# A change to a kernel

A Trainium2 kernel in raw Bass. Each change is traced through the code before it is run; then its result is given, and at the end why.

## The inputs

From the reference program:

~~~python
kernel_name = 'mk_sandwich_d1_jaxref_r4_7a4c79'
_drawn_inputs = setup_inputs
def setup_inputs(seed: int=0):
    np.random.seed(seed)
    _w = jnp.asarray
    def _L0_attn_setup():
        import jax, jax.numpy as jnp
        import numpy as np
        B, N, D = (8, 256, 256)
        H = 16
        HD = D // H
        key = jax.random.key(seed)
        ks = jax.random.split(key, 5)
        s = 0.02
        return {'x': jax.random.normal(ks[0], (B, N, D), dtype=jnp.float32), 'w_attn': jax.random.normal(ks[1], (D, 3 * D), dtype=jnp.float32) * s, 'b_attn': jnp.zeros((3 * D,), dtype=jnp.float32), 'w_proj': jax.random.normal(ks[2], (D, D), dtype=jnp.float32) * s, 'b_proj': jnp.zeros((D,), dtype=jnp.float32)}
    _L0_attn_in = _L0_attn_setup()
    def _L0_ffn_setup():
        import jax, jax.numpy as jnp
        import numpy as np
        D_IN, D_HID = (256, 1024)
        def _ternary(key, shape):
            return jax.random.randint(key, shape, -1, 2).astype(jnp.float32)
        def _tlin(x, w, s):
            return jnp.einsum('bsi,oi->bso', x, w) * s
        key = jax.random.key(seed)
        ks = jax.random.split(key, 12)
        inv = lambda fan: 1.0 / np.sqrt(fan).astype(np.float32)
        return {'x': jax.random.normal(ks[0], (4, 512, D_IN), dtype=jnp.float32), 'w1_w': _ternary(ks[1], (D_HID, D_IN)), 'w1_s': jax.random.uniform(ks[2], (D_HID,), dtype=jnp.float32) * inv(D_IN), 'w2_w': _ternary(ks[3], (D_HID, D_IN)), 'w2_s': jax.random.uniform(ks[4], (D_HID,), dtype=jnp.float32) * inv(D_IN), 'h1_w': _ternary(ks[5], (D_HID, D_HID)), 'h1_s': jax.random.uniform(ks[6], (D_HID,), dtype=jnp.float32) * inv(D_HID), 'h2_w': _ternary(ks[7], (D_HID, D_HID)), 'h2_s': jax.random.uniform(ks[8], (D_HID,), dtype=jnp.float32) * inv(D_HID), 'w3_w': _ternary(ks[9], (D_IN, D_HID)), 'w3_s': jax.random.uniform(ks[10], (D_IN,), dtype=jnp.float32) * inv(D_HID)}
    _L0_ffn_in = _L0_ffn_setup()
    _d = {'L0_attn_x': _L0_attn_in['x'], 'L0_attn_w_attn': _L0_attn_in['w_attn'], 'L0_attn_b_attn': _L0_attn_in['b_attn'], 'L0_attn_w_proj': _L0_attn_in['w_proj'], 'L0_attn_b_proj': _L0_attn_in['b_proj'], 'L0_ffn_w1_w': _L0_ffn_in['w1_w'], 'L0_ffn_w1_s': _L0_ffn_in['w1_s'], 'L0_ffn_w2_w': _L0_ffn_in['w2_w'], 'L0_ffn_w2_s': _L0_ffn_in['w2_s'], 'L0_ffn_h1_w': _L0_ffn_in['h1_w'], 'L0_ffn_h1_s': _L0_ffn_in['h1_s'], 'L0_ffn_h2_w': _L0_ffn_in['h2_w'], 'L0_ffn_h2_s': _L0_ffn_in['h2_s'], 'L0_ffn_w3_w': _L0_ffn_in['w3_w'], 'L0_ffn_w3_s': _L0_ffn_in['w3_s']}
    _x0 = _d['L0_attn_x']
    _d['L0_attn_x'] = jax.random.normal(jax.random.fold_in(jax.random.key(seed), 1), (1, 4096, 256), dtype=_x0.dtype)
    del _x0
    return _d
def setup_inputs(seed=0):
    import zlib
    import numpy as np
    out = dict(_drawn_inputs(seed))
    spreads = {'L0_attn_b_attn': (0.0, 0.1), 'L0_attn_b_proj': (0.0, 0.1)}
    factors = {}
    for name, (base, spread) in spreads.items():
        noise = np.random.default_rng([zlib.crc32(name.encode()), seed]).standard_normal(out[name].shape)
        drawn = base * np.exp(spread * noise) if base else spread * noise
        out[name] = jnp.asarray(drawn.astype(out[name].dtype))
    for name, factor in factors.items():
        out[name] = (out[name] * factor).astype(out[name].dtype)
    return out
~~~

## The kernel

This version passes the check below. Parts that the changes do not touch are left out, as marked.

~~~python
from contextlib import ExitStack
import concourse.bass as bass
from concourse import mybir
F32 = mybir.dt.float32
BF = mybir.dt.bfloat16
FR = mybir.dt.float32r
I32 = mybir.dt.int32
ALU = mybir.AluOpType
ACT = mybir.ActivationFunctionType
AX = mybir.AxisListType
T = 4096
D = 256
H = 16
HD = 16
F = 1024
CW = 512
NC = T // CW
GH = 4
NG = H // GH
SLOTS = 4
PBN = 8
STB = [0, 1, 2]
MXB = [3, 4, 5]
OUB = [6, 7]
MARGIN = 3
NEG = -1.0e30
EPS = 1e-5
KPART = [0, 0, 1, 0, 2, 1]
QPART = [0, 1, 0, 2, 0, 1]
ROWS = 96
# ... lines 31 to 34 left out
class Program:
# ... lines 36 to 38 left out
    def put(self, engine, make, wait=(), inc=None, general=False):
        wait = [w for w in wait if w is not None]
        step = None
        if inc is not None:
            step = 16 if engine == "sync" or isinstance(make, Dma) else 1
            inc.n += step
        self.queues[engine].append((make, wait, inc, step, general))
        return (inc, inc.n) if inc is not None else None
    def branch(self, flag, ready):
# ... lines 48 to 63 left out
    def emit(self, e, queue, reached):
        for make, wait, inc, step, _ in queue:
            for sem, value in wait:
                if reached.get(id(sem), 0) < value:
# ... lines 68 to 70 left out
            if inc is not None:
                ins.then_inc(inc.handle, step)
class Dma:
    def __init__(self, dst, src):
        self.dst, self.src = (a.bitcast(F32) if a.dtype == FR else a for a in (dst, src))
    def __call__(self, e):
        return e.dma_start(self.dst, self.src)
def build(nc, x, w_attn, b_attn, b_qk, w_proj, b_proj, w1t, w1_s, w2t, w2_s, h1t, h1_s, h2t, h2_s,
          w3t, w3_s, ident, out):
    scr = nc.dram_tensor("qk_parts", (3, 2 * D, T), BF, kind="Internal").ap()
    mscr = nc.dram_tensor("row_max", (NG * NC, 3, GH * CW), BF, kind="Internal").ap()
    oscr = nc.dram_tensor("attn_out", (D, T), F32, kind="Internal").ap()
    dscr = nc.dram_tensor("attn_den", (H, T), F32, kind="Internal").ap()
    ctx = ExitStack()
    with ctx:
        def sb(name, shape, dt=F32):
            return ctx.enter_context(nc.sbuf_tensor(name, shape, dt))
        def sem(name):
            return Count(ctx.enter_context(nc.semaphore(name)))
        base = -(-nc.sbuf_base // 32) * 32
        sb("area", [128, 18432 + 16384 + 8192 + 8704])
        def at(name, first, n, dt=F32):
            return nc.alloc_sbuf_tensor_at(name, [128, n], dt, offset=base + 4 * first)
        A0, A1, A2, A3 = 0, 18432, 18432 + 16384, 18432 + 16384 + 8192
        r4 = at("r4", A0, 18432)
        r1 = at("r1", A1, 16384)
        r2 = at("r2", A2, 8192)
        V = at("V", A3, 8704)[:, :].rearrange("p (t h d) -> p t h d", t=T // 128, h=H)
        wres = at("wres", A0, 14336, FR)
        tail = at("tail", A0 + 14336, 3072)
# ... lines 101 to 110 left out
        flag = sb("flag", [1, 1])
        idf = sb("idf", [128, 128])
        idb = sb("idb", [128, 128], BF)
        mask_q = sb("mask_q", [128, 128], BF)
        mask_k = sb("mask_k", [128, 128], BF)
        wa = r2[:, 4096:5632].rearrange("p (k n) -> p k n", k=2)
        ba = sb("ba", [128, 4])
        bv = sb("bv", [128, D])
        stats = sb("stats", [128, 4, 6])
        mv = sb("mv", [128, 4, 2])
        ve = sb("ve", [128, 4])
        rstd = sb("rstd", [128, 4])
        half = sb("half", [128, 4])
# ... lines 124 to 127 left out
        ps = ctx.enter_context(nc.psum_tensor("ps", [128, 8, 512], F32))
        KS = r1[:, :].bitcast(BF).rearrange("p (b h t) -> p b h t", b=2, h=GH)
        QS = r2[:, 0:4096].bitcast(BF).rearrange("p (s h t) -> p s h t", s=SLOTS, h=GH)
        PB = r2[:, 4096:8192].rearrange("p (n t) -> p n t", n=PBN)
        P = Program()
        put = P.put
# ... lines 134 to 136 left out
        t_id = put("sync", Dma(idf[:, :], ident), inc=s_id)
# ... lines 138 to 140 left out
        t_w = put("sync", Dma(bv[:, :], b_attn[2 * D:3 * D].rearrange("(a n) -> a n", a=1)
                              .to_broadcast([128, D])), inc=s_w)
# ... lines 143 to 148 left out
        t_c = put("vector", lambda e: e.tensor_copy(idb[:, :], idf[:, :]), [t_id], s_c)
# ... lines 150 to 158 left out
        s_st = sem("s_st")
        s_pw = sem("s_pw")
        def norm_scale(tiles, ready):
            for i, a in enumerate(tiles):
                t = put("vector", lambda e, i=i, a=a: e.bn_stats(stats[:, i, :], a), ready, s_st)
            for i in range(4):
                t1 = put("vector", lambda e, i=i: e.bn_aggr(mv[:, i, :], stats[:, i, :]), [t], s_st)
            t2 = put("vector", lambda e: e.tensor_scalar(ve[:, :], mv[:, :, 0:2].rearrange(
                "p i c -> p c i")[:, 1, :], EPS, None, ALU.add), [t1], s_st)
            return put("gpsimd", lambda e: e.tensor_tensor(rstd[:, :], ve[:, :], half[:, :],
                       ALU.pow), [t2], s_pw)
        def cut(buf):
            o = buf * 9216
            v = r4[:, o:o + 9216]
            return dict(
                X=v[:, 0:1024].rearrange("p (i d) -> p i d", i=4),
                XT=v[:, 1024:2048].rearrange("p (k t) -> p k t", k=2),
                T0=v[:, 2048:4096].rearrange("p (f t) -> p f t", f=4),
                R=v[:, 4096:6144].rearrange("p (f t) -> p f t", f=4),
                TP=[v[:, 6144 + 1024 * i:7168 + 1024 * i].bitcast(BF)
                    .rearrange("p (f t) -> p f t", f=4) for i in range(3)])
        bufs = [cut(0), cut(1)]
        s_x = [sem("s_x0"), sem("s_x1")]
        s_xn = sem("s_xn")
        s_tr = sem("s_tr")
        s_xt = sem("s_xt")
        s_qk = sem("s_qk")
        s_t0 = sem("s_t0")
        s_pt = sem("s_pt")
        s_v = sem("s_v")
        s_ve = sem("s_ve")
        s_scr = sem("s_scr")
        s_ksl = [sem(f"s_k{g}") for g in range(NG)]
        s_ql = [sem(f"s_q{s}") for s in range(SLOTS)]
        xn_done, parts_done, scr_done, xt_done, t_pv = {}, {}, {}, {}, {}
        bank_free = [t_c] * 8
        scr_sems = [sem("s_scr0"), sem("s_scr1")]
        xload = {}
        def load_x(c):
            b = bufs[c % 2]
            xload[c] = put("sync", Dma(b["X"], x[c * CW:(c + 1) * CW, :].rearrange(
                "(i p) d -> p i d", p=128)), [xn_free.get(c - 2)], s_x[c % 2])
        xn_free = {}
        def load_k(g, c, wait):
            last = None
            for i in range(6):
                last = put("sync", Dma(
                    KS[16 * i:16 * i + 16, g % 2, :, c * CW:(c + 1) * CW],
                    scr[KPART[i], D + 64 * g:D + 64 * g + 64, c * CW:(c + 1) * CW].rearrange(
                        "(h d) t -> d h t", d=HD)), wait, s_ksl[g])
            return last
        kload = {}
        load_x(0)
        load_x(1)
        for c in range(NC):
            b = bufs[c % 2]
            t_r = norm_scale([b["X"][:, i, :] for i in range(4)], [xload[c]])
            for i in range(4):
                t_xn = put("vector", lambda e, b=b, i=i: e.tensor_scalar(
                    b["X"][:, i, :], b["X"][:, i, :], mv[:, i, 0:1], rstd[:, i:i + 1],
                    ALU.subtract, ALU.mult), [t_r], s_xn)
            for k in range(2):
                for i in range(4):
                    t_tr = put("tensor", lambda e, b=b, k=k, i=i: e.transpose(
                        ps[:, k, 128 * i:128 * i + 128], b["X"][:, i, 128 * k:128 * k + 128],
                        idf[:, :]), [t_xn, bank_free[k], t_id], s_tr)
            xn_free[c] = t_tr
            for k in range(2):
                t_xt = put("scalar", lambda e, b=b, k=k: e.copy(b["XT"][:, k, :], ps[:, k, :]),
                           [t_tr, t_pv.get(c - 2)], s_xt)
                bank_free[k] = t_xt
            if c + 2 < NC:
                load_x(c + 2)
            for f in range(4):
                for k in range(2):
                    t_qk = put("tensor", lambda e, b=b, f=f, k=k: e.matmul(
                        ps[:, 2 + f % 2, :], wa[:, k, 128 * f:128 * f + 128], b["XT"][:, k, :],
                        start=(k == 0), stop=(k == 1)), [t_xt, t_w, bank_free[2 + f % 2]],
                        s_qk if k else None)
                t_t0 = put("scalar", lambda e, b=b, f=f: e.activation(
                    b["T0"][:, f, :], ps[:, 2 + f % 2, :], ACT.Identity, bias=ba[:, f:f + 1]),
                    [t_qk, parts_done.get(c - 2)], s_t0)
                bank_free[2 + f % 2] = t_t0
                put("vector", lambda e, b=b, f=f: e.tensor_copy(
                    b["TP"][0][:, f, :], b["T0"][:, f, :]), [t_t0, scr_done.get(c - 2)], s_pt)
            for i in range(4):
                for k in range(2):
                    t_v = put("tensor", lambda e, b=b, i=i, k=k: e.matmul(
                        ps[:, 4 + i % 2, 0:D], b["XT"][:, k, 128 * i:128 * i + 128],
                        wa[:, k, 2 * D:3 * D], start=(k == 0), stop=(k == 1)),
                        [bank_free[4 + i % 2]], s_v if k else None)
                bank_free[4 + i % 2] = put("vector", lambda e, c=c, i=i: e.tensor_tensor(
                    V[:, 4 * c + i, :, 0:HD], ps[:, 4 + i % 2, 0:D].rearrange(
                        "p (h d) -> p h d", h=H), bv[:, :].rearrange("p (h d) -> p h d", h=H),
                    ALU.add), [t_v, t_w], s_ve)
            t_pv[c] = t_v
            t_a = (s_pt, s_pt.n)
            for f in range(4):
                t_b = put("vector", lambda e, b=b, f=f: e.tensor_tensor(
                    b["R"][:, f, :], b["T0"][:, f, :], b["TP"][0][:, f, :], ALU.subtract),
                    [t_a], s_pt)
            for f in range(4):
                t_d = put("vector", lambda e, b=b, f=f: e.tensor_copy(
                    b["TP"][1][:, f, :], b["R"][:, f, :]), [t_b], s_pt)
            for f in range(4):
                parts_done[c] = put("vector", lambda e, b=b, f=f: e.tensor_tensor(
                    b["TP"][2][:, f, :], b["R"][:, f, :], b["TP"][1][:, f, :], ALU.subtract),
                    [t_d], s_pt)
            for i in range(3):
                scr_done[c] = put("sync", Dma(
                    scr[i].rearrange("(f p) t -> p f t", p=128)[:, :, c * CW:(c + 1) * CW],
                    b["TP"][i]), [t_a, parts_done[c]], scr_sems[c % 2])
            kload[0, c] = (0, [scr_done[c]])
        for g in range(2):
            for c in range(NC):
                t_k = load_k(g, c, [scr_done[c]])
            kload[g] = t_k
        units = []
        for g in range(NG):
            order = range(NC) if g % 2 == 0 else range(NC - 1, -1, -1)
            units += [(g, c) for c in order]
        s_ap = sem("s_ap")
        s_mx = sem("s_mx")
        s_mt = sem("s_mt")
# ... lines 283 to 287 left out
        s_pv = sem("s_pv")
        s_oc = sem("s_oc")
        s_os = [sem("s_os0"), sem("s_os1")]
        OB = tail[:, 1024:2048].rearrange("p (b t) -> p b t", b=2)
        qload, mload, st_done, os_done = {}, {}, {}, {}
        ms_done, mw_done = {}, {}
        ap_free = [bank_free[b] for b in MXB]
        st_free = [bank_free[b] for b in STB]
        pb_free = [None] * PBN
        o_free = [t_c, t_c]
        npiece = 0
        scr_all = [scr_done[NC - 2], scr_done[NC - 1]]
        def load_q(u):
            g, c = units[u]
            s = u % SLOTS
            for i in range(6):
                qload[u] = put("sync", Dma(
                    QS[16 * i:16 * i + 16, s, :, :],
                    scr[QPART[i], 64 * g:64 * g + 64, c * CW:(c + 1) * CW].rearrange(
                        "(h d) t -> d h t", d=HD)), [*scr_all, st_done.get(u - SLOTS)], s_ql[s])
        def piece(u, h, qt, k):
            nonlocal npiece
            g, c = units[u]
            b = npiece % len(MXB)
            npiece += 1
            n = CW if k < c else 128 * (qt + 1)
            bank = ps[:, MXB[b], :]
            lhs = QS[0:ROWS, u % SLOTS, h, 128 * qt:128 * qt + 128]
            rhs = KS[0:ROWS, g % 2, h, CW * k:CW * k + n]
            diag = k == c
            t = put("tensor", lambda e: e.matmul(bank[:, 0:n], lhs, rhs, start=True,
                    stop=not diag), [ap_free[b], qload[u], kload[g], *scr_all],
                    None if diag else s_ap)
            if diag:
                t = put("tensor", lambda e: e.matmul(bank[:, n - 128:n], idb[:, :], mask_q[:, :],
                        start=False, stop=True), [t_mask, t_c], s_ap)
            dst = mp[:, u % 2, 4 * h + qt, k:k + 1]
            ap_free[b] = put("vector", lambda e: e.tensor_reduce(dst, bank[:, 0:n], AX.X, ALU.max),
                             [t], s_mx)
        def row_max(u):
            nonlocal npiece
            g, c = units[u]
            b = npiece % len(MXB)
            npiece += 1
            bank = ps[:, MXB[b], :]
            t = put("vector", lambda e: e.tensor_reduce(mm[:, :], mp[:, u % 2, :, 0:c + 1], AX.X,
                    ALU.max), [(s_mx, s_mx.n), (s_mt, s_mt.n)], s_ms)
            t = put("tensor", lambda e: e.transpose(bank[0:16, 0:128], mm[:, :], idf[:, :]),
                    [t, ap_free[b]], s_mt)
            t = put("vector", lambda e: e.tensor_scalar(m1[:, 0, :], bank[0:16, 0:128], -1.0, None,
                    ALU.mult), [t, mw_done.get(u - 1)], s_ms)
            t = put("vector", lambda e: e.scalar_tensor_tensor(
                out=mr[:, :], in0=bank[0:16, 0:128], scalar=-1.0, in1=m1[:, 0, :], op0=ALU.mult,
                op1=ALU.subtract), [t], s_ms)
            ap_free[b] = t
            t = put("vector", lambda e: e.tensor_copy(m1[:, 1, :], mr[:, :]), [t], s_ms)
            t = put("vector", lambda e: e.tensor_tensor(m1[:, 2, :], mr[:, :], m1[:, 1, :],
                    ALU.subtract), [t], s_ms)
            mw_done[u] = put("sync", Dma(mscr[u].rearrange("i (p q) -> p i q", q=128), m1[:, :, :]),
                             [t], s_mw[u % 2])
            s = u % SLOTS
            mload[u] = put("sync", Dma(QS[ROWS:ROWS + 3, s, :, :].rearrange("i h t -> i (h t)"),
                           mscr[u]), [mw_done[u], st_done.get(u - SLOTS)], s_mr[s])
        nst = 0
        def scores(u, kt, h):
            nonlocal nst
            g, c = units[u]
            off = 128 * max(0, kt - 4 * c)
            b = nst % len(STB)
            pb = nst % PBN
            nst += 1
            bank = ps[:, STB[b], :]
            diag = kt >= 4 * c
            lhs = KS[0:ROWS + 3, g % 2, h, 128 * kt:128 * kt + 128]
            rhs = QS[0:ROWS + 3, u % SLOTS, h, off:CW]
            t = put("tensor", lambda e: e.matmul(bank[:, off:CW], lhs, rhs, start=True,
                    stop=not diag), [st_free[b], mload[u], qload[u], kload[g]],
                    None if diag else s_sT)
            if diag:
                t = put("tensor", lambda e: e.matmul(bank[:, off:off + 128], idb[:, :],
                        mask_k[:, :], start=False, stop=True), [t_mask], s_sT)
            st_done[u] = t
            st_free[b] = put("scalar", lambda e: e.activation(PB[:, pb, off:CW], bank[:, off:CW],
                             ACT.Exp, scale=HD ** -0.5), [t, pb_free[pb]], s_ex)
            return st_free[b], pb
        def values(u, kt, done):
            g, c = units[u]
            off = 128 * max(0, kt - 4 * c)
            o = ps[:, OUB[u % 2], :]
            for h in range(GH):
                ex, pb = done[h]
                t = put("tensor", lambda e, h=h, pb=pb: e.matmul(
                    o[32 * h:32 * h + HD + 1, off:CW], V[:, kt, GH * g + h, :],
                    PB[:, pb, off:CW], start=(kt == 0), stop=(kt == 4 * c + 3),
                    tile_position=(0, 32 * h)), [done[-1][0], o_free[u % 2]],
                    s_pv if h == 3 else None)
            for ex, pb in done:
                pb_free[pb] = t
            return t
        def flush(u, t):
            g, c = units[u]
            ob = OB[:, u % 2, :]
            t = put("scalar", lambda e: e.copy(ob, ps[:, OUB[u % 2], :]),
                    [t, *os_done.get(u - 2, [])], s_oc)
            o_free[u % 2] = t
            for h in range(GH):
                put("sync", Dma(oscr[16 * (GH * g + h):16 * (GH * g + h) + 16,
                                     c * CW:(c + 1) * CW], ob[32 * h:32 * h + 16, :]),
                    [t], s_os[u % 2])
                z = put("sync", Dma(dscr[GH * g + h:GH * g + h + 1, c * CW:(c + 1) * CW],
                                    ob[32 * h + 16:32 * h + 17, :]), [t], s_os[u % 2])
            os_done[u] = [z]
        def row_max_pieces():
            for u, (g, c) in enumerate(units):
                for h in range(GH):
                    for qt in range(4):
                        for k in range(c + 1):
                            piece(u, h, qt, k)
                            if (h, qt, k) == (GH - 1, 3, c):
                                row_max(u)
                            yield
# ... lines 409 to 413 left out
        WP = tail[:, 0:512].rearrange("p (k n) -> p k n", k=2)
        S1 = tail[:, 512:520]
        S2 = tail[:, 520:528]
        G1 = tail[:, 528:536]
        G2 = tail[:, 536:544]
        STG = [tail[:, 2048 + 512 * i:2560 + 512 * i] for i in range(2)]
        LO = wst[:, 0:512]
        HI = wst[:, 512:1024]
        h2hi = nc.dram_tensor("h2_hi", (F, F), F32, kind="Internal").ap()
        lows = {n: nc.dram_tensor(f"low_{n}", shape, F32, kind="Internal").ap()
# ... lines 424 to 429 left out
        s_wd = sem("s_wd")
        s_we = sem("s_we")
        s_wl = sem("s_wl")
        free4 = [*scr_all, parts_done[NC - 1], (s_tr, s_tr.n), t_pv[NC - 1]]
        def split_weights():
            n = 0
            abs_done, lo_out, hi_out = {}, None, None
            put("sync", Dma(WP, w_proj.rearrange("(k p) n -> p k n", p=128)), free4, s_wl)
            for dst, src in ((S1, w1_s), (S2, w2_s), (G1, h1_s), (G2, h2_s)):
                put("sync", Dma(dst, src), free4, s_wl)
            for name, src, res in (("w1", w1t, W1), ("w2", w2t, W2), ("h1", h1t, H1),
                                   ("h2", h2t, None), ("w3", w3t, W3)):
                K, N = src.shape
                kk, nn = max(1, 512 // N), min(512, N)
                for k in range(0, K // 128, kk):
                    for j in range(0, N, nn):
                        def part(a):
                            return a.rearrange("(k p) n -> p k n", p=128)[:, k:k + kk, j:j + nn]
                        def flat(a):
                            return a.rearrange("p (k n) -> p k n", k=kk)
                        stage = STG[n % 2]
                        hi = flat(HI) if res is None else res[:, k:k + kk, j:j + nn]
                        t = put("sync", Dma(flat(stage), part(src)),
                                [*free4, abs_done.get(n - 2)], s_wx[n % 2])
                        yield
                        th = put("scalar", lambda e, hi=hi, st=stage: e.copy(hi, flat(st)),
                                 [t, *free4, hi_out if res is None else None], s_wh)
                        yield
                        tl = put("gpsimd", lambda e, hi=hi, st=stage: e.tensor_tensor(
                            flat(LO), flat(st), hi, ALU.subtract), [th, lo_out, (s_wa, s_wa.n)], s_wb)
                        lo_out = put("sync", Dma(part(lows[name]), flat(LO)), [tl], s_wd)
                        if res is None:
                            hi_out = put("sync", Dma(part(h2hi), flat(HI)), [th], s_we)
                        yield
                        abs_done[n] = put("scalar", lambda e, n=n, st=stage: e.activation(
                            st, LO, ACT.Abs, accum_out=acc[:, n:n + 1]), [tl], s_wa)
                        n += 1
                        yield
            self_done.extend([abs_done[n - 1], lo_out, hi_out])
# ... lines 469 to 471 left out
        begin = [sum(length[:u]) for u in range(len(units))]
        def wanted(t):
            return sum(4 * n * min(max((t - (b - n - MARGIN)) / n, 0), 1)
                       for b, n in zip(begin, length))
        for u in range(min(SLOTS, len(units))):
            load_q(u)
        pieces = row_max_pieces()
        queued = step = 0
        late = None
        for u in range(len(units)):
            if u and u + SLOTS - 1 < len(units):
                load_q(u + SLOTS - 1)
            if u % NC == 0 and 2 <= u // NC + 1 < NG:
                for c in range(NC):
                    kload[u // NC + 1] = load_k(u // NC + 1, c, [st_done[u - 1], *scr_all])
            for kt in range(length[u]):
                while queued < wanted(step):
                    next(pieces, None)
                    queued += 1
                goal = wanted(step + 1)
                done = []
                for h in range(GH):
                    done.append(scores(u, kt, h))
                    while queued < goal - (3 - h) * (goal - wanted(step)) / 4:
                        next(pieces, None)
                        queued += 1
                if late is not None:
                    t_last = values(*late)
                    if late[1] == length[late[0]] - 1:
                        flush(late[0], t_last)
                late = (u, kt, done)
                step += 1
                if step > 24 and step % 2:
                    next(split, None)
        for _ in split:
            pass
# ... lines 508 to 510 left out
        attn = [*os_done[u_last - 1], *os_done[u_last]]
        pe_end = t_last
        XX = [late3[:, 1024 * b:1024 + 1024 * b].rearrange("p (i d) -> p i d", i=4)
              for b in range(2)]
        YY = late3[:, 2048:3072].rearrange("p (i d) -> p i d", i=4)
        OT = late3[:, 3072:4096].rearrange("p (k t) -> p k t", k=2)
        ZZ = late3[:, 3072:4096].rearrange("p (i d) -> p i d", i=4)
        BP = late3[:, 4096:4352]
        S3 = late3[:, 4352:4608]
        DN = tail[:, 1024:2048].rearrange("p (k t) -> p k t", k=2)
        SG = [tail[:, 2048 + 512 * b:2560 + 512 * b] for b in range(2)]
        XT = [[xtr[:, 2048 * b + 1024 * i:2048 * b + 1024 * i + 1024].rearrange(
            "p (k t) -> p k t", k=2) for i in range(2)] for b in range(2)]
        HA = [har[:, 4096 * i:4096 * i + 4096].rearrange("p (k t) -> p k t", k=8) for i in range(2)]
        HB = [hbr[:, 4096 * i:4096 * i + 4096].rearrange("p (k t) -> p k t", k=8) for i in range(2)]
        WL = wlr[:, :]
        for dst, src in ((BP, b_proj), (S3, w3_s)):
# ... lines 528 to 551 left out
        s_in = [sem("s_in0"), sem("s_in1")]
# ... lines 553 to 565 left out
        s_out = [sem("s_o0"), sem("s_o1")]
        last_exp = (s_ex, s_ex.n)
        fin = (s_oc, s_oc.n)
        bank = {b: [last_exp, fin, *ap_free, pe_end] for b in range(8)}
        on_done, pj_done, y_free, t3_done, l1_done, out_done = {}, {}, {}, {}, {}, {}
        ot_free = [pe_end]
        in_done = {}
        def load_in(c):
            for k in range(2):
# ... lines 575 to 577 left out
                for h in range(8):
                    put("sync", Dma(DN[16 * h:16 * h + 16, k, :],
                                    dscr[8 * k + h:8 * k + h + 1, c * CW:(c + 1) * CW]
                                    .to_broadcast([16, CW])), [on_done.get(c - 1)], s_in[c % 2])
            in_done[c] = put("sync", Dma(XX[c % 2], x[c * CW:(c + 1) * CW, :].rearrange(
                "(i p) d -> p i d", p=128)), [out_done.get(c - 2)], s_in[c % 2])
        def front_a(c):
            X, Y = XX[c % 2], YY
            t = put("vector", lambda e: e.reciprocal(DN, DN), [in_done[c]], s_on)
            on_done[c] = t = put("vector", lambda e: e.tensor_tensor(OT, OT, DN, ALU.mult), [t], s_on)
            for i in range(4):
                b = 4 + i % 2
                for k in range(2):
                    tp = put("tensor", lambda e, b=b, i=i, k=k: e.matmul(
                        ps[:, b, 0:D], OT[:, k, 128 * i:128 * i + 128], WP[:, k, :],
                        start=(k == 0), stop=(k == 1)), [t, t_wl, *bank[b]], s_pj if k else None)
                ty = put("vector", lambda e, b=b, i=i: e.tensor_tensor(
                    Y[:, i, :], ps[:, b, 0:D], BP, ALU.add), [tp, t3_done.get(c - 1)], s_y)
                bank[b] = [ty]
            pj_done[c] = tp
            tr = norm_scale([Y[:, i, :] for i in range(4)], [ty])
            for i in range(4):
                t = put("vector", lambda e, i=i: e.tensor_scalar(
                    Y[:, i, :], Y[:, i, :], mv[:, i, 0:1], rstd[:, i:i + 1], ALU.subtract,
                    ALU.mult), [tr], s_y)
            t = put("vector", lambda e: e.tensor_tensor(X, X, Y, ALU.add), [t], s_x1)
            tr = norm_scale([X[:, i, :] for i in range(4)], [t])
            for i in range(4):
                t = put("vector", lambda e, i=i: e.tensor_scalar(
                    Y[:, i, :], X[:, i, :], mv[:, i, 0:1], rstd[:, i:i + 1], ALU.subtract,
                    ALU.mult), [tr], s_y)
            y_free[c] = t
# ... lines 610 to 628 left out
        def product(name, W, m, src, nk, wait):
# ... lines 630 to 634 left out
            for k in range(nk):
                put("tensor", lambda e, k=k: e.matmul(ps[:, b, :], W[:, k, ms], src[0][:, k, :],
                    start=(k == 0), stop=False), [*wait(k), *bank[b]])
                tw = put("tensor", lambda e, k=k: e.matmul(ps[:, b, :], low[:, k, :],
                         src[0][:, k, :], start=False, stop=False), [tl],
# ... lines 640 to 643 left out
            return b, t
        def two_parts(a, dst, m, wait):
            th = put("vector", lambda e: e.tensor_copy(dst[0][:, m, :], a), wait, s_sp)
            return put("vector", lambda e: e.tensor_tensor(dst[1][:, m, :], a, dst[0][:, m, :],
                       ALU.subtract), [th], s_sp)
        nsg = 0
        def layer1(c):
# ... lines 651 to 667 left out
            return done
        def layer(name, W, S, src, dst, ready, free, s):
            nonlocal nsg
            done = []
# ... lines 672 to 681 left out
        def layer4(c, ready):
            X = XX[c % 2]
# ... lines 684 to 748 left out
def kernel(**inputs):
# ... lines 750 to 753 left out
    def a(name):
        return np.asarray(inputs[name])
# ... lines 756 to 771 left out
    args = [nc.dram_tensor(k, v.shape, mb.dt.from_np(v.dtype), kind="ExternalInput").ap()
            for k, v in arrays.items()]
    out = nc.dram_tensor("out_0", (T, D), F32, kind="ExternalOutput").ap()
# ... lines 775 to 778 left out
~~~

## The check

Each version is built for the chip and then run in the instruction-level simulator with its race detector on. The run must end, and the outputs must be finite and agree with the reference within bounds. A version can fail by a data race, a semaphore race, a deadlock, NaN or inf, wrong values, a read of memory that it has not written, or a refusal by the build. The simulator fills memory that was never written with NaN and refuses most reads of bytes that still belong to an earlier tile. The race detector takes semaphore waits and drains, with what follows from them, as order. Queue order serves between TensorE's matmuls and transposes, except in the row-tile case below; on another engine it does not order a compute instruction's write after an earlier compute instruction's read, whatever the distance. It also counts as data races, when nothing orders them, two engines on one PSUM bank and 32-partition quadrant, reads included; two matmuls from different row tiles of one tiling mode into one bank and quadrant; and two Pool instructions in which different Q7 cores both read or both write the same 16 partitions, the cores being counted from each operand's start partition. A wait on an engine's compute instruction covers its earlier compute instructions. Most reads of SBUF or PSUM bytes last written under another tensor's name are refused, padding included.

## Change 1, to the kernel above

~~~diff
--- before.py
+++ after.py
@@ -22,6 +22,7 @@
 STB = [0, 1, 2]
 MXB = [3, 4, 5]
 OUB = [6, 7]
+PAHEAD = 2
 MARGIN = 3
 NEG = -1.0e30
 EPS = 1e-5
@@ -113,7 +114,7 @@
         idb = sb("idb", [128, 128], BF)
         mask_q = sb("mask_q", [128, 128], BF)
         mask_k = sb("mask_k", [128, 128], BF)
-        wa = r2[:, 4096:5632].rearrange("p (k n) -> p k n", k=2)
+        wa = r4[:, 16384:17920].rearrange("p (k n) -> p k n", k=2)
         ba = sb("ba", [128, 4])
         bv = sb("bv", [128, D])
         stats = sb("stats", [128, 4, 6])
@@ -168,16 +169,15 @@
             return put("gpsimd", lambda e: e.tensor_tensor(rstd[:, :], ve[:, :], half[:, :],
                        ALU.pow), [t2], s_pw)
         def cut(buf):
-            o = buf * 9216
-            v = r4[:, o:o + 9216]
+            v = r4[:, 7168 * buf:7168 * buf + 7168]
             return dict(
                 X=v[:, 0:1024].rearrange("p (i d) -> p i d", i=4),
                 XT=v[:, 1024:2048].rearrange("p (k t) -> p k t", k=2),
                 T0=v[:, 2048:4096].rearrange("p (f t) -> p f t", f=4),
-                R=v[:, 4096:6144].rearrange("p (f t) -> p f t", f=4),
-                TP=[v[:, 6144 + 1024 * i:7168 + 1024 * i].bitcast(BF)
+                TP=[v[:, 4096 + 1024 * i:5120 + 1024 * i].bitcast(BF)
                     .rearrange("p (f t) -> p f t", f=4) for i in range(3)])
         bufs = [cut(0), cut(1)]
+        RR = r4[:, 14336:16384].rearrange("p (f t) -> p f t", f=4)
         s_x = [sem("s_x0"), sem("s_x1")]
         s_xn = sem("s_xn")
         s_tr = sem("s_tr")
@@ -187,92 +187,134 @@
         s_pt = sem("s_pt")
         s_v = sem("s_v")
         s_ve = sem("s_ve")
-        s_scr = sem("s_scr")
         s_ksl = [sem(f"s_k{g}") for g in range(NG)]
         s_ql = [sem(f"s_q{s}") for s in range(SLOTS)]
-        xn_done, parts_done, scr_done, xt_done, t_pv = {}, {}, {}, {}, {}
-        bank_free = [t_c] * 8
+        parts_done, scr_done, t_pv, v_done, xn_free, xt_done = {}, {}, {}, {}, {}, {}
         scr_sems = [sem("s_scr0"), sem("s_scr1")]
-        xload = {}
+        xload, kload = {}, {}
+        ring_free = [t_c] * len(MXB)
+        taken = 0
+        def take():
+            nonlocal taken
+            r = taken % len(MXB)
+            taken += 1
+            return r, ps[:, MXB[r], :]
         def load_x(c):
             b = bufs[c % 2]
             xload[c] = put("sync", Dma(b["X"], x[c * CW:(c + 1) * CW, :].rearrange(
                 "(i p) d -> p i d", p=128)), [xn_free.get(c - 2)], s_x[c % 2])
-        xn_free = {}
         def load_k(g, c, wait):
-            last = None
             for i in range(6):
-                last = put("sync", Dma(
+                kload[g, c] = put("sync", Dma(
                     KS[16 * i:16 * i + 16, g % 2, :, c * CW:(c + 1) * CW],
                     scr[KPART[i], D + 64 * g:D + 64 * g + 64, c * CW:(c + 1) * CW].rearrange(
                         "(h d) t -> d h t", d=HD)), wait, s_ksl[g])
-            return last
-        kload = {}
-        load_x(0)
-        load_x(1)
-        for c in range(NC):
+        def turned_input(c):
             b = bufs[c % 2]
-            t_r = norm_scale([b["X"][:, i, :] for i in range(4)], [xload[c]])
             for i in range(4):
-                t_xn = put("vector", lambda e, b=b, i=i: e.tensor_scalar(
+                t = put("vector", lambda e, i=i: e.bn_stats(stats[:, i, :], b["X"][:, i, :]),
+                        [xload[c]], s_st)
+                yield
+            for i in range(4):
+                t1 = put("vector", lambda e, i=i: e.bn_aggr(mv[:, i, :], stats[:, i, :]), [t], s_st)
+            yield
+            t2 = put("vector", lambda e: e.tensor_scalar(ve[:, :], mv[:, :, 0:2].rearrange(
+                "p i c -> p c i")[:, 1, :], EPS, None, ALU.add), [t1], s_st)
+            t_r = put("gpsimd", lambda e: e.tensor_tensor(rstd[:, :], ve[:, :], half[:, :],
+                      ALU.pow), [t2], s_pw)
+            for _ in range(3):
+                yield
+            for i in range(4):
+                t_xn = put("vector", lambda e, i=i: e.tensor_scalar(
                     b["X"][:, i, :], b["X"][:, i, :], mv[:, i, 0:1], rstd[:, i:i + 1],
                     ALU.subtract, ALU.mult), [t_r], s_xn)
+                yield
             for k in range(2):
+                r, bank = take()
                 for i in range(4):
-                    t_tr = put("tensor", lambda e, b=b, k=k, i=i: e.transpose(
-                        ps[:, k, 128 * i:128 * i + 128], b["X"][:, i, 128 * k:128 * k + 128],
-                        idf[:, :]), [t_xn, bank_free[k], t_id], s_tr)
+                    t_tr = put("tensor", lambda e, k=k, i=i, bank=bank: e.transpose(
+                        bank[:, 128 * i:128 * i + 128], b["X"][:, i, 128 * k:128 * k + 128],
+                        idf[:, :]), [t_xn, ring_free[r], t_id], s_tr)
+                xt_done[c] = ring_free[r] = put("scalar", lambda e, k=k, bank=bank: e.copy(
+                    b["XT"][:, k, :], bank), [t_tr, t_pv.get(c - 2)], s_xt)
+                yield
             xn_free[c] = t_tr
-            for k in range(2):
-                t_xt = put("scalar", lambda e, b=b, k=k: e.copy(b["XT"][:, k, :], ps[:, k, :]),
-                           [t_tr, t_pv.get(c - 2)], s_xt)
-                bank_free[k] = t_xt
             if c + 2 < NC:
                 load_x(c + 2)
-            for f in range(4):
-                for k in range(2):
-                    t_qk = put("tensor", lambda e, b=b, f=f, k=k: e.matmul(
-                        ps[:, 2 + f % 2, :], wa[:, k, 128 * f:128 * f + 128], b["XT"][:, k, :],
-                        start=(k == 0), stop=(k == 1)), [t_xt, t_w, bank_free[2 + f % 2]],
-                        s_qk if k else None)
-                t_t0 = put("scalar", lambda e, b=b, f=f: e.activation(
-                    b["T0"][:, f, :], ps[:, 2 + f % 2, :], ACT.Identity, bias=ba[:, f:f + 1]),
-                    [t_qk, parts_done.get(c - 2)], s_t0)
-                bank_free[2 + f % 2] = t_t0
-                put("vector", lambda e, b=b, f=f: e.tensor_copy(
-                    b["TP"][0][:, f, :], b["T0"][:, f, :]), [t_t0, scr_done.get(c - 2)], s_pt)
-            for i in range(4):
-                for k in range(2):
-                    t_v = put("tensor", lambda e, b=b, i=i, k=k: e.matmul(
-                        ps[:, 4 + i % 2, 0:D], b["XT"][:, k, 128 * i:128 * i + 128],
-                        wa[:, k, 2 * D:3 * D], start=(k == 0), stop=(k == 1)),
-                        [bank_free[4 + i % 2]], s_v if k else None)
-                bank_free[4 + i % 2] = put("vector", lambda e, c=c, i=i: e.tensor_tensor(
-                    V[:, 4 * c + i, :, 0:HD], ps[:, 4 + i % 2, 0:D].rearrange(
-                        "p (h d) -> p h d", h=H), bv[:, :].rearrange("p (h d) -> p h d", h=H),
-                    ALU.add), [t_v, t_w], s_ve)
-            t_pv[c] = t_v
-            t_a = (s_pt, s_pt.n)
-            for f in range(4):
-                t_b = put("vector", lambda e, b=b, f=f: e.tensor_tensor(
-                    b["R"][:, f, :], b["T0"][:, f, :], b["TP"][0][:, f, :], ALU.subtract),
-                    [t_a], s_pt)
-            for f in range(4):
-                t_d = put("vector", lambda e, b=b, f=f: e.tensor_copy(
-                    b["TP"][1][:, f, :], b["R"][:, f, :]), [t_b], s_pt)
-            for f in range(4):
-                parts_done[c] = put("vector", lambda e, b=b, f=f: e.tensor_tensor(
-                    b["TP"][2][:, f, :], b["R"][:, f, :], b["TP"][1][:, f, :], ALU.subtract),
-                    [t_d], s_pt)
+        def projections(c):
+            b = bufs[c % 2]
+            t0, t1, t2, t3 = {}, {}, {}, {}
+            for n in range(8):
+                if n < 4:
+                    r, bank = take()
+                    for k in range(2):
+                        t = put("tensor", lambda e, f=n, k=k, bank=bank: e.matmul(
+                            bank, wa[:, k, 128 * f:128 * f + 128], b["XT"][:, k, :],
+                            start=(k == 0), stop=(k == 1)), [xt_done[c], t_w, ring_free[r]],
+                            s_qk if k else None)
+                    t0[n] = ring_free[r] = put("scalar", lambda e, f=n, bank=bank: e.activation(
+                        b["T0"][:, f, :], bank, ACT.Identity, bias=ba[:, f:f + 1]),
+                        [t, parts_done.get(c - 2)], s_t0)
+                    yield
+                if 4 <= n and n % 2 == 0:
+                    r, bank = take()
+                    for i in (n - 4, n - 3):
+                        half_bank = bank[:, 256 * (i % 2):256 * (i % 2) + 256]
+                        for k in range(2):
+                            t = put("tensor", lambda e, i=i, k=k, o=half_bank: e.matmul(
+                                o, b["XT"][:, k, 128 * i:128 * i + 128], wa[:, k, 2 * D:3 * D],
+                                start=(k == 0), stop=(k == 1)), [ring_free[r]],
+                                s_v if k else None)
+                        yield
+                    for i in (n - 4, n - 3):
+                        v_done[c] = put("vector", lambda e, i=i, o=bank[
+                            :, 256 * (i % 2):256 * (i % 2) + 256]: e.tensor_tensor(
+                            V[:, 4 * c + i, :, 0:HD], o.rearrange("p (h d) -> p h d", h=H),
+                            bv[:, :].rearrange("p (h d) -> p h d", h=H), ALU.add), [t, t_w], s_ve)
+                        yield
+                    ring_free[r] = v_done[c]
+                    t_pv[c] = t
+                if 1 <= n < 5:
+                    f = n - 1
+                    t1[f] = put("vector", lambda e, f=f: e.tensor_copy(
+                        b["TP"][0][:, f, :], b["T0"][:, f, :]), [t0[f], scr_done.get(c - 2)], s_pt)
+                    yield
+                if 2 <= n < 6:
+                    f = n - 2
+                    t2[f] = put("vector", lambda e, f=f: e.tensor_tensor(
+                        RR[:, f, :], b["T0"][:, f, :], b["TP"][0][:, f, :], ALU.subtract),
+                        [t1[f]], s_pt)
+                    yield
+                if 3 <= n < 7:
+                    f = n - 3
+                    t3[f] = put("vector", lambda e, f=f: e.tensor_copy(
+                        b["TP"][1][:, f, :], RR[:, f, :]), [t2[f]], s_pt)
+                    yield
+                if 4 <= n < 8:
+                    f = n - 4
+                    parts_done[c] = put("vector", lambda e, f=f: e.tensor_tensor(
+                        b["TP"][2][:, f, :], RR[:, f, :], b["TP"][1][:, f, :], ALU.subtract),
+                        [t3[f]], s_pt)
+                    yield
             for i in range(3):
                 scr_done[c] = put("sync", Dma(
                     scr[i].rearrange("(f p) t -> p f t", p=128)[:, :, c * CW:(c + 1) * CW],
-                    b["TP"][i]), [t_a, parts_done[c]], scr_sems[c % 2])
-            kload[0, c] = (0, [scr_done[c]])
-        for g in range(2):
+                    b["TP"][i]), [parts_done[c]], scr_sems[c % 2])
+            load_k(0, c, [scr_done[c]])
+            load_q(c)
+            load_k(1, c, [scr_done[c]])
+        def inputs():
+            yield from turned_input(0)
             for c in range(NC):
-                t_k = load_k(g, c, [scr_done[c]])
-            kload[g] = t_k
+                ahead = turned_input(c + 1) if c + 1 < NC else iter(())
+                for _ in projections(c):
+                    yield
+                    next(ahead, None)
+                for _ in ahead:
+                    yield
+                yield "chunk"
+        load_x(0)
+        load_x(1)
         units = []
         for g in range(NG):
             order = range(NC) if g % 2 == 0 else range(NC - 1, -1, -1)
@@ -291,12 +333,9 @@
         OB = tail[:, 1024:2048].rearrange("p (b t) -> p b t", b=2)
         qload, mload, st_done, os_done = {}, {}, {}, {}
         ms_done, mw_done = {}, {}
-        ap_free = [bank_free[b] for b in MXB]
-        st_free = [bank_free[b] for b in STB]
+        st_free = [t_c for b in STB]
         pb_free = [None] * PBN
         o_free = [t_c, t_c]
-        npiece = 0
-        scr_all = [scr_done[NC - 2], scr_done[NC - 1]]
         def load_q(u):
             g, c = units[u]
             s = u % SLOTS
@@ -304,42 +343,36 @@
                 qload[u] = put("sync", Dma(
                     QS[16 * i:16 * i + 16, s, :, :],
                     scr[QPART[i], 64 * g:64 * g + 64, c * CW:(c + 1) * CW].rearrange(
-                        "(h d) t -> d h t", d=HD)), [*scr_all, st_done.get(u - SLOTS)], s_ql[s])
+                        "(h d) t -> d h t", d=HD)), [scr_done[c], st_done.get(u - SLOTS)], s_ql[s])
         def piece(u, h, qt, k):
-            nonlocal npiece
             g, c = units[u]
-            b = npiece % len(MXB)
-            npiece += 1
             n = CW if k < c else 128 * (qt + 1)
-            bank = ps[:, MXB[b], :]
+            b, bank = take()
             lhs = QS[0:ROWS, u % SLOTS, h, 128 * qt:128 * qt + 128]
             rhs = KS[0:ROWS, g % 2, h, CW * k:CW * k + n]
             diag = k == c
             t = put("tensor", lambda e: e.matmul(bank[:, 0:n], lhs, rhs, start=True,
-                    stop=not diag), [ap_free[b], qload[u], kload[g], *scr_all],
+                    stop=not diag), [ring_free[b], qload[u], kload[g, k]],
                     None if diag else s_ap)
             if diag:
                 t = put("tensor", lambda e: e.matmul(bank[:, n - 128:n], idb[:, :], mask_q[:, :],
                         start=False, stop=True), [t_mask, t_c], s_ap)
             dst = mp[:, u % 2, 4 * h + qt, k:k + 1]
-            ap_free[b] = put("vector", lambda e: e.tensor_reduce(dst, bank[:, 0:n], AX.X, ALU.max),
+            ring_free[b] = put("vector", lambda e: e.tensor_reduce(dst, bank[:, 0:n], AX.X, ALU.max),
                              [t], s_mx)
         def row_max(u):
-            nonlocal npiece
             g, c = units[u]
-            b = npiece % len(MXB)
-            npiece += 1
-            bank = ps[:, MXB[b], :]
+            b, bank = take()
             t = put("vector", lambda e: e.tensor_reduce(mm[:, :], mp[:, u % 2, :, 0:c + 1], AX.X,
                     ALU.max), [(s_mx, s_mx.n), (s_mt, s_mt.n)], s_ms)
             t = put("tensor", lambda e: e.transpose(bank[0:16, 0:128], mm[:, :], idf[:, :]),
-                    [t, ap_free[b]], s_mt)
+                    [t, ring_free[b]], s_mt)
             t = put("vector", lambda e: e.tensor_scalar(m1[:, 0, :], bank[0:16, 0:128], -1.0, None,
                     ALU.mult), [t, mw_done.get(u - 1)], s_ms)
             t = put("vector", lambda e: e.scalar_tensor_tensor(
                 out=mr[:, :], in0=bank[0:16, 0:128], scalar=-1.0, in1=m1[:, 0, :], op0=ALU.mult,
                 op1=ALU.subtract), [t], s_ms)
-            ap_free[b] = t
+            ring_free[b] = t
             t = put("vector", lambda e: e.tensor_copy(m1[:, 1, :], mr[:, :]), [t], s_ms)
             t = put("vector", lambda e: e.tensor_tensor(m1[:, 2, :], mr[:, :], m1[:, 1, :],
                     ALU.subtract), [t], s_ms)
@@ -361,7 +394,7 @@
             lhs = KS[0:ROWS + 3, g % 2, h, 128 * kt:128 * kt + 128]
             rhs = QS[0:ROWS + 3, u % SLOTS, h, off:CW]
             t = put("tensor", lambda e: e.matmul(bank[:, off:CW], lhs, rhs, start=True,
-                    stop=not diag), [st_free[b], mload[u], qload[u], kload[g]],
+                    stop=not diag), [st_free[b], mload[u], qload[u], kload[g, kt // 4]],
                     None if diag else s_sT)
             if diag:
                 t = put("tensor", lambda e: e.matmul(bank[:, off:off + 128], idb[:, :],
@@ -379,7 +412,7 @@
                 t = put("tensor", lambda e, h=h, pb=pb: e.matmul(
                     o[32 * h:32 * h + HD + 1, off:CW], V[:, kt, GH * g + h, :],
                     PB[:, pb, off:CW], start=(kt == 0), stop=(kt == 4 * c + 3),
-                    tile_position=(0, 32 * h)), [done[-1][0], o_free[u % 2]],
+                    tile_position=(0, 32 * h)), [done[-1][0], o_free[u % 2], v_done[kt // 4]],
                     s_pv if h == 3 else None)
             for ex, pb in done:
                 pb_free[pb] = t
@@ -430,8 +463,9 @@
         s_wd = sem("s_wd")
         s_we = sem("s_we")
         s_wl = sem("s_wl")
-        free4 = [*scr_all, parts_done[NC - 1], (s_tr, s_tr.n), t_pv[NC - 1]]
         def split_weights():
+            free4 = [scr_done[NC - 2], scr_done[NC - 1], parts_done[NC - 1], (s_tr, s_tr.n),
+                     t_pv[NC - 1]]
             n = 0
             abs_done, lo_out, hi_out = {}, None, None
             put("sync", Dma(WP, w_proj.rearrange("(k p) n -> p k n", p=128)), free4, s_wl)
@@ -473,35 +507,56 @@
         def wanted(t):
             return sum(4 * n * min(max((t - (b - n - MARGIN)) / n, 0), 1)
                        for b, n in zip(begin, length))
-        for u in range(min(SLOTS, len(units))):
-            load_q(u)
         pieces = row_max_pieces()
-        queued = step = 0
+        chunks = inputs()
+        ends = [-15, -10] + [2 * c * c - 2 * c - 7 - PAHEAD for c in range(2, NC)]
+        per = 60
+        chunk = in_chunk = queued = 0
+        def advance(upto):
+            nonlocal chunk, in_chunk, queued
+            t = min(advance.at, upto)
+            while True:
+                while chunk < NC:
+                    first = ends[chunk - 1] if chunk else -40
+                    if in_chunk >= per * (t - first) / (ends[chunk] - first) and t < ends[chunk]:
+                        break
+                    if next(chunks) == "chunk":
+                        chunk, in_chunk = chunk + 1, 0
+                    else:
+                        in_chunk += 1
+                while queued < wanted(t):
+                    next(pieces)
+                    queued += 1
+                if t >= upto:
+                    break
+                t = min(t + 0.1, upto)
+            advance.at = t
+        advance.at = -40
+        step = 0
         late = None
+        unloaded = []
         for u in range(len(units)):
-            if u and u + SLOTS - 1 < len(units):
-                load_q(u + SLOTS - 1)
-            if u % NC == 0 and 2 <= u // NC + 1 < NG:
-                for c in range(NC):
-                    kload[u // NC + 1] = load_k(u // NC + 1, c, [st_done[u - 1], *scr_all])
+            if u and NC <= u + SLOTS - 1 < len(units):
+                unloaded.append(u + SLOTS - 1)
             for kt in range(length[u]):
-                while queued < wanted(step):
-                    next(pieces, None)
-                    queued += 1
-                goal = wanted(step + 1)
+                while unloaded and chunk == NC:
+                    load_q(unloaded.pop(0))
+                advance(step)
+                g = u // NC + 1
+                k = step - begin[NC * (g - 1)]
+                if 2 <= g < NG and k % 8 == 0 and k < 8 * NC:
+                    load_k(g, k // 8, [st_done[NC * (g - 1) - 1]])
                 done = []
                 for h in range(GH):
                     done.append(scores(u, kt, h))
-                    while queued < goal - (3 - h) * (goal - wanted(step)) / 4:
-                        next(pieces, None)
-                        queued += 1
+                    advance(step + (h + 1) / 4)
                 if late is not None:
                     t_last = values(*late)
                     if late[1] == length[late[0]] - 1:
                         flush(late[0], t_last)
                 late = (u, kt, done)
                 step += 1
-                if step > 24 and step % 2:
+                if step > 84 and step % 2:
                     next(split, None)
         for _ in split:
             pass
@@ -566,7 +621,7 @@
         s_out = [sem("s_o0"), sem("s_o1")]
         last_exp = (s_ex, s_ex.n)
         fin = (s_oc, s_oc.n)
-        bank = {b: [last_exp, fin, *ap_free, pe_end] for b in range(8)}
+        bank = {b: [last_exp, fin, *ring_free, pe_end] for b in range(8)}
         on_done, pj_done, y_free, t3_done, l1_done, out_done = {}, {}, {}, {}, {}, {}
         ot_free = [pe_end]
         in_done = {}
~~~

### Trace

1. Hunks in order.
 - `PAHEAD = 2` is added.
 - `wa` moves from `r2[:, 4096:5632]` to `r4[:, 16384:17920]`.
 - `cut` shrinks to 7168 columns per buffer. The residual becomes one shared `RR = r4[:, 14336:16384]`.
 - `take()` makes one ring over banks 3, 4 and 5 with `ring_free`.
 - `load_k` records `kload[g, c]` per chunk, still on `s_ksl[g]`.
 - `turned_input` and `projections` are generators over chunks.
 - `load_q` waits on `scr_done[c]` in place of `*scr_all`. `piece` waits on `kload[g, k]`, `scores` on `kload[g, kt // 4]`, `values` on `v_done`.
 - `free4` moves inside `split_weights`.
 - `advance` interleaves chunks, pieces and steps. The split starts after step 84.
 - The last phase uses `ring_free`.

2. Space and legality. Two buffers take 0..14336, `RR` takes 14336..16384, `wa` takes 16384..17920, all inside 18432. Inside a buffer, TP ends at 4096 + 3072 = 7168. No new instruction kind appears. The `wa` load names the variable, so it follows the move; its line is left out.

3. Do `stats`, `mv` and `rstd` hold across chunks? The first `bn_aggr` of a chunk waits on `t`, a later Vector instruction than the previous chunk's normalisations, and that wait covers them. The Pool op waits on `t2`. `bn_stats` follows `t_r` of the previous chunk on Vector, and `t_r` depends on the earlier `bn_aggr`. This is ordered.

4. Is the shared `RR` safe between chunks? The write of `RR[:, f]` waits on `t1[f]`, a count on `s_pt` higher than all earlier `parts_done`. That covers the previous chunk's reads. TP overwrites follow `scr_done.get(c - 2)`, waited in the TP[0] copy. T0 waits on `parts_done.get(c - 2)`. XT waits on `t_pv.get(c - 2)`. Within the first phase these close.

5. Schedule. `ends` = -15, -10, -5, 3, 15, 31, 51, 75. `begin[c]` for group 0 is 2c(c+1), taking length 4(c+1); that line is left out, but `late[1] == length - 1` beside `stop=(kt == 4 * c + 3)` agrees with it. Pieces of unit 0 start at t = 0 - 4 - 3 = -7. So chunks 0 and 1 are fully queued before the first piece, and chunks 3 to 7 overlap scores.

6. K loads. Chunk 0 issues six DMAs on `s_ksl[0]`, each +16, so `kload[0, 0]` = 96. Chunk 1 issues six more on the same semaphore: `kload[0, 1]` = 192. Can the wait for 96 be met by chunk 1's increments? The chunk 1 loads wait only on `scr_done[1]`. That store waits on `parts_done[1]`, a Vector count that depends on x, TensorE projections and ScalarE copies, none of which waits on `s_ksl[0]`. The first reader of `kload[0, 0]` is `piece(0, ...)`, queued at t = -7, after chunk 1 ended at -10. So no wait on `s_ksl[0]` orders the completion of chunk 0's loads before chunk 1's start. The Trainium skill's DMA page says completion is not FIFO per issuing engine, and that two DMAs in flight on one semaphore can fill each other's count. If both were in flight together, five loads of chunk 0 and one of chunk 1 would give 96 as well.

7. Did the removed code have this intermediate wait? It had `kload[g] = t_k`, the value after all eight chunks (768), which only the whole set can reach. The change turns that into partial waits at 96, 192 and so on. `load_k(1, c)` has the same shape on `s_ksl[1]`. For g >= 2 the eight loads per group share a semaphore and wait only on an old `st_done`, so they can be in flight together. Other in-flight streams use parity or slot semaphores: `s_x[c % 2]`, `scr_sems[c % 2]`, `s_ql[s]`. `s_ql[s]` is reused only after `st_done.get(u - SLOTS)`, which followed `qload`. Those stay sound.

8. `RR` against `tail`. `tail` starts at r4 column 14336 and `OB = tail[:, 1024:2048]` is r4 15360..16384. That is `RR[:, 2]` and `RR[:, 3]`. Do they overlap in time? `flush(0)` is queued at step 4, after `advance(5)`. Chunk 4 runs from t = 3 to 15 at five yields per step, so ten yields are done: n = 0..3 give 1 + 2 + 3 + 4 = 10. `RR[:, 2]` is written at n = 4, after the flush in queue order. Its wait `t1[2]` leads to `t0[2]`, a ScalarE instruction before the flush. The V add ahead of it waits on TensorE, not on the flush. The sync DMAs reading `OB[:, 0]` are waited on only by `flush(2)`. So the DMA reads are unordered with Vector's write: a data race as well.

9. The ring across yields. A V pair takes bank r, yields four times, and only then sets `ring_free[r] = v_done[c]`. Chunk 5 yields 60 times in 16 steps, so four yields span about one step and about four pieces. Three takes return to r with the stale `ring_free[r]`, and a piece's matmul can overwrite the bank before the V adds read it. In chunk 0 the transposes of chunk 1 take only two banks in that window (their 13th and 14th resumes), so nothing wraps there. The first trips are clean and later ones are not.

10. `wa` against STG (`tail[:, 2048:3072]`). The split starts at step 85, after chunk 7 ends at 75, and `free4` includes `t_pv[NC - 1]`. The `free4` list is evaluated at the generator's first `next`, when those keys exist. This closes.

11. Deadlock. The DMA queue waits of chunk c's scratch stores and K loads lead only to vector parts and scratch stores already queued. `load_q(c)` for c >= 4 waits on `st_done.get(c - 4)`: for c = 4 the call ends near t = 15, and unit 0's scores end at step 3. For c = 5 it is at 31, past unit 1. The keys exist and no cycle shows.

12. Weighing. Steps 8 and 9 each break order, and step 6 likely does. The K semaphore is met first: its reader is the first piece, before any score, flush or wrapped V bank. It does not depend on the schedule's timing. The `OB` and ring conflicts come from step 4 on. The forecast is a semaphore race on `s_ksl[0]`, with a data race the next most likely report.

Verdict before the run: it fails with a semaphore race (chance of passing: 3 in 100).

### Result

The version failed with a data race.

~~~text
PsumBankConflict: PSUM bank conflict (core 0): DVE READ(ps) and the earlier PE WRITE(ps) both use PSUM bank 4, partitions 0-31, and nothing orders them: the earlier instruction is PE instruction #146 and engine DVE is only synchronized with PE instructions through #144.
Prior Instruction I-2424 :  PE Matmult out=[dt.float32@ps_set+2304:[[4096, 128], [1, 128]]] in=[dt.bfloat16@mask_q_set:[[128, 128], [1, 128]], dt.bfloat16@idb_set:[[128, 128], [1, 128]]] start_tensor_calc=False stop_tensor_calc=True tile_size=(128, 128) tile_position=(0, 0)  update:S[s_ap]++1
Current Instruction I-24824 : DVE TensorTensor wait:S[s_v]>=14 out=[dt.float32@V_52_set+3264:[[8704, 128], [17, 16], [1, 16]]] in=[dt.float32@ps_set+2048:[[4096, 128], [1, 256]], dt.float32@bv_set:[[256, 128], [1, 256]]] op=AluOpType.add  update:S[s_ve]++1
~~~

## Trying a fix

Step 9 found this: the Vector add at `V_52_set+3264` (tile 12, chunk 3) waits `s_v>=14`, PE #144, while piece matmul #146 took bank 4. Free banks before yielding. Step 8 also holds: keep residuals in T0, away from `OB`. For step 6, separate K semaphores per chunk.

~~~diff
--- before.py
+++ after.py
@@ -178,5 +178,4 @@
                     .rearrange("p (f t) -> p f t", f=4) for i in range(3)])
         bufs = [cut(0), cut(1)]
-        RR = r4[:, 14336:16384].rearrange("p (f t) -> p f t", f=4)
         s_x = [sem("s_x0"), sem("s_x1")]
         s_xn = sem("s_xn")
@@ -188,5 +187,5 @@
         s_v = sem("s_v")
         s_ve = sem("s_ve")
-        s_ksl = [sem(f"s_k{g}") for g in range(NG)]
+        s_ksl = [sem(f"s_k{i}") for i in range(2 * NC)]
         s_ql = [sem(f"s_q{s}") for s in range(SLOTS)]
         parts_done, scr_done, t_pv, v_done, xn_free, xt_done = {}, {}, {}, {}, {}, {}
@@ -209,5 +208,5 @@
                     KS[16 * i:16 * i + 16, g % 2, :, c * CW:(c + 1) * CW],
                     scr[KPART[i], D + 64 * g:D + 64 * g + 64, c * CW:(c + 1) * CW].rearrange(
-                        "(h d) t -> d h t", d=HD)), wait, s_ksl[g])
+                        "(h d) t -> d h t", d=HD)), wait, s_ksl[NC * (g % 2) + c])
         def turned_input(c):
             b = bufs[c % 2]
@@ -266,5 +265,4 @@
                                 start=(k == 0), stop=(k == 1)), [ring_free[r]],
                                 s_v if k else None)
-                        yield
                     for i in (n - 4, n - 3):
                         v_done[c] = put("vector", lambda e, i=i, o=bank[
@@ -272,7 +270,7 @@
                             V[:, 4 * c + i, :, 0:HD], o.rearrange("p (h d) -> p h d", h=H),
                             bv[:, :].rearrange("p (h d) -> p h d", h=H), ALU.add), [t, t_w], s_ve)
-                        yield
                     ring_free[r] = v_done[c]
                     t_pv[c] = t
+                    yield
                 if 1 <= n < 5:
                     f = n - 1
@@ -283,5 +281,5 @@
                     f = n - 2
                     t2[f] = put("vector", lambda e, f=f: e.tensor_tensor(
-                        RR[:, f, :], b["T0"][:, f, :], b["TP"][0][:, f, :], ALU.subtract),
+                        b["T0"][:, f, :], b["T0"][:, f, :], b["TP"][0][:, f, :], ALU.subtract),
                         [t1[f]], s_pt)
                     yield
@@ -289,10 +287,10 @@
                     f = n - 3
                     t3[f] = put("vector", lambda e, f=f: e.tensor_copy(
-                        b["TP"][1][:, f, :], RR[:, f, :]), [t2[f]], s_pt)
+                        b["TP"][1][:, f, :], b["T0"][:, f, :]), [t2[f]], s_pt)
                     yield
                 if 4 <= n < 8:
                     f = n - 4
                     parts_done[c] = put("vector", lambda e, f=f: e.tensor_tensor(
-                        b["TP"][2][:, f, :], RR[:, f, :], b["TP"][1][:, f, :], ALU.subtract),
+                        b["TP"][2][:, f, :], b["T0"][:, f, :], b["TP"][1][:, f, :], ALU.subtract),
                         [t3[f]], s_pt)
                     yield
~~~

Every `take()` now records its reader before another user can run. Each K semaphore gets six loads, and its reuse follows `st_done`, after the earlier count was waited on. T0 is overwritten only after its TP[0] copy, and ScalarE reuses it after `parts_done`. A chunk has 22 yields, so chunk 4 still ends after unit 0's scores. Twelve more semaphores should fit. The risk is a left-out line that overlaps the moved buffers or `wa`. Chance of passing: 82 in 100.

The patched version passed the check.

The run confirms that the three mends together pass; it proves none alone, and the patched version was not run on a chip. The patch cures the fault and gives up only the yields inside a V pair and the separate `RR`. "waits `s_v>=14`, PE #144" misreads the message: #144 is the latest PE instruction DVE is synchronized with. Count 14 on `s_v` is the i = 1 matmul of the pair. The piece queued between that matmul and the i = 0 add ends at #144, and its maximum, ahead of the add in the Vector queue, waits on it; so the `s_v` wait reaches only to an instruction before #144.

## Why change 1 failed

The rule is the code's own bank release: whoever calls `take()` must record the bank's last reader in `ring_free[r]` before the ring comes round to that bank again, which is the third call after its own. The Trainium skill's PSUM page forbids the overlap as well, and a chip is harmed too: the piece's `start=True` matmul can overwrite V sums, or collide with the read.

Before the change V had banks 4 and 5 outside any ring, each add stood straight after its matmuls, and pieces started after the chunk loop.

The trace in hindsight. Step 9 had the mechanism, but placed it in chunk 5. Chunk 3 is paced from -5 to 3, at 7.5 yields per step. Units 0 and 1 each want 4 pieces per step until -3, and units 1 and 2 do from -3 to 1, so 8 pieces per step in all. That is slightly more than one take per yield, so the three yields up to the one after the i = 0 add can cover three takes. Step 9 also took `per = 60` for the number of yields in a chunk: it sets only the pace, and `projections` yields 28 times in the failing version. At that pace chunk 3 is queued by about t = -1.3, so step 5 was wrong that it overlaps scores, and step 12 was wrong that the ring conflicts come only from step 4 on. The same misreading made steps 10 and 11 put the ends of chunks 4, 5 and 7 too late; the orders that they conclude still hold.

Step 12 also went wrong in forecasting a semaphore race on `s_ksl[0]`. The failing run did not report the partial waits on `s_ksl[g]`, though pieces that wait on them had been queued; why is not shown. Step 12 took those waits for a fault that the check reports.

Step 8's overlap is real in the printed layout: `OB` is r4 15360..16384, the upper half of `RR`. No run reported it, and the patched version lacks it.

To carry over. When straight-line code becomes a generator over a shared bank ring, check that the bank's last reader is recorded as the release before the ring can return to that bank. Leaving no yield between the take and the record is the simple way to ensure it. Count takes per yield at the busiest overlap of units, not at an average one.
